# A change to a kernel

A Trainium2 kernel in raw Bass. Each change is traced through the code before it is run; then its result is given, and at the end why.

## The inputs

From the reference program:

~~~python
kernel_name = 'mk_seq_postln_d1_jaxref_r8_e239b9'
~~~

The reference program's inputs, by name, type and shape:

~~~text
L0_attn_x: float32 [4, 1024, 128]
L0_attn_W_attn: float32 [384, 128]
L0_attn_b_attn: float32 [384]
L0_attn_W_proj: float32 [128, 128]
L0_attn_b_proj: float32 [128]
L0_ffn_Wr: float32 [128, 8]
L0_ffn_br: float32 [8]
L0_ffn_W1: float32 [8, 128, 512]
L0_ffn_b1: float32 [8, 512]
L0_ffn_W2: float32 [8, 512, 128]
L0_ffn_b2: float32 [8, 128]
~~~

## The kernel

This version passes the check below. Parts that the changes do not touch are left out, as marked.

~~~python
from contextlib import ExitStack
import concourse.bass as bass
from concourse import mybir
F32 = mybir.dt.float32
BF16 = mybir.dt.bfloat16
U32 = mybir.dt.uint32
ALU = mybir.AluOpType
ACT = mybir.ActivationFunctionType
AX = mybir.AxisListType
P = 128
B, T, C = 4, 1024, 128
NH = 16
HD = C // NH
E, H = 8, 512
QUADS = 4
HQ = NH // QUADS
TILES = T // P
N = B * T
NT = N // P
BANK = 512
PARTS = 3
GRP = 32
SHIFT_ROW = PARTS * GRP
SCALE = 1.0 / HD ** 0.5
MASKED = -1.0e30
EPS = 1e-5
STACK_DMAS = 2 * PARTS * PARTS
# ... lines 28 to 46 left out
MAX_FILLS = max_fills()
GROUPS = exp_groups()
NMAX = len(MAX_FILLS)
NG = len(GROUPS)
FILLS = [HQ // g[5] for g in GROUPS]
FILL0 = [sum(FILLS[:g]) for g in range(NG)]
NEXP = sum(FILLS)
DIAG = [g for g in range(NG) if GROUPS[g][4]]
NDIAG = len(DIAG)
LAST_OF_CHUNK = [max(g for g in range(NG) if GROUPS[g][0] == c) for c in range(2)]
PT_SLOTS = 4
LAG = 2
RING = 3
AHEAD = 12
assert NMAX == NEXP
def taken_before(u, k):
    return u * NEXP + (k - RING if k >= RING else max(j for j in range(NEXP) if j % RING == k) - NEXP) + 1
# ... lines 64 to 68 left out
SIDE = [
# ... lines 70 to 75 left out
START = ["q0+", "k0+", "q1+", "k1+", "v0+", "v1+", "mt+"]
FLUSH = ["otr1-", "ont0-", "y0-", "ont1-", "y1-", "xt0-", "xt1-", "rl-"]
SIDE_BASE = [sum(len(SIDE[p]) for p in range(q)) for q in range(QUADS)]
SIDE_N = sum(len(s) for s in SIDE)
SIDE_OFF = len(START) - sum(1 for _, j in SIDE[0] if j.endswith("-"))
# ... lines 81 to 95 left out
def flush_at(job):
    last = [j for _, j in SIDE[QUADS - 1] if not absent(B - 1, QUADS - 1, j)][-1]
    return side_at(B - 1, QUADS - 1, last) + 1 + FLUSH.index(job)
def wait_apart(eng, true_by_now, *waits):
    values = [v if isinstance(v, int) else eng.to_reg(v) for _, v in waits]
    eng.wait_ge(*true_by_now)
    for (sem, _), value in zip(waits, values):
        eng.wait_ge(sem, value)
# ... lines 104 to 109 left out
def attention(nc, ctx, x, xT, ropeT, wqkvT, bqk, bv_rows, wpT, bp_rows, wr, br_rows, x1_dram, logits):
    def sb(name, shape, dt):
        return ctx.enter_context(nc.sbuf_tensor(name, shape, dt))
    def ps(name, shape, dt):
        return ctx.enter_context(nc.psum_tensor(name, shape, dt))
    def sem(name):
        return ctx.enter_context(nc.semaphore(name))
    ident = sb("ident", [P, P], F32)
# ... lines 118 to 127 left out
    minus_half = sb("minus_half", [P, TILES], F32)
# ... lines 129 to 148 left out
    stats = sb("stats", [P, TILES, 6], F32)
    mv = sb("mv", [P, TILES, 2], F32)
    var_e = sb("var_e", [P, TILES], F32)
    rstd = sb("rstd", [P, TILES], F32)
# ... lines 153 to 160 left out
    const_set = sem("const_set")
# ... lines 162 to 188 left out
    ln_step = sem("ln_step")
    var_ready = sem("var_ready")
    rstd_done = sem("rstd_done")
    x1_ready = sem("x1_ready")
    x1_out = sem("x1_out")
    NCONST = 8
    CONSTS_IN = (const_in, 16 * NCONST)
    CHUNKS = [(c, which) for c in range(T // BANK) for which in range(2)]
    block = ctx.enter_context(nc.Block())
    @block.sync
    def _(sp):
        for dst, src in ((w_qkv, wqkvT), (rope, ropeT), (b_qk, bqk), (b_v, bv_rows), (w_p, wpT), (b_p, bp_rows),
                         (w_r, wr), (b_r, br_rows)):
# ... lines 202 to 271 left out
        pool.affine_select(out=ident[:, :], in_=ident[:, :], compare_op=ALU.not_equal, fill=1.0, base=0,
                           pattern=[[-1, P]], channel_multiplier=1).then_inc(const_set, 1)
        pool.affine_select(out=causal[:, :], in_=causal[:, :], compare_op=ALU.is_ge, fill=MASKED, base=0,
                           pattern=[[-1, P]], channel_multiplier=1).then_inc(const_set, 1)
# ... lines 276 to 349 left out
        for c, which in CHUNKS:
# ... lines 351 to 693 left out
def experts_dense(nc, ctx, x1_dram, logits, w1T, w2T, b1T, b2, out):
    def sb(name, shape, dt):
        return ctx.enter_context(nc.sbuf_tensor(name, shape, dt))
    def ps(name, shape, dt):
        return ctx.enter_context(nc.psum_tensor(name, shape, dt))
    def sem(name):
        return ctx.enter_context(nc.semaphore(name))
    HC = H // P
    CT = BANK // P
    NC = NT // CT
    w1 = sb("w1", [P, E, H], F32)
    w2 = sb("w2", [P, E, HC, C], F32)
    b1 = sb("b1", [P, E, HC], F32)
    b2s = sb("b2s", [E, C], F32)
    ident = sb("ident2", [P, P], F32)
    iota_e = sb("iota_e", [P, E], F32)
    top = sb("top", [P, NT, 8], F32)
    topi = sb("topi", [P, NT, 8], U32)
    topf = sb("topf", [P, NT, 2], F32)
    diff = sb("diff", [P, NT], F32)
    ex = sb("ex", [P, NT], F32)
    den = sb("den", [P, NT], F32)
    g12 = sb("g12", [P, 2, NT], F32)
    hot = sb("hot", [P, 2, NT, E], F32)
    gates = sb("gates", [P, NT, E], F32)
    xin = sb("xin", [P, 2, CT, C], F32)
    xt = sb("xt", [P, BANK], F32)
    gt = sb("gt", [E, CT, P], F32)
    gchunk = sb("gchunk", [P, CT, E], F32)
    hid = sb("hid", [P, 2, HC, BANK], F32)
    acc = sb("acc", [P, 2, CT, C], F32)
    stats = sb("stats2", [P, CT, 6], F32)
    mv = sb("mv2", [P, CT, 2], F32)
    var_e = sb("var_e2", [P, CT], F32)
    rstd = sb("rstd2", [P, CT], F32)
    minus_half = sb("minus_half2", [P, CT], F32)
    y_out = sb("y_out", [P, 2, CT, C], F32)
    hp = [ps(f"hp{i}", [P, BANK], F32) for i in range(4)]
    yp = [ps(f"yp{i}", [P, BANK], F32) for i in range(2)]
    tp = ps("tp", [P, BANK], F32)
    bp = ps("bp", [P, BANK], F32)
    w_in = sem("w_in")
    const_set = sem("const_set2")
    x_in = [sem(f"x_in{s}") for s in range(2)]
    top_done = sem("top_done")
    gate_step = sem("gate_step")
    diff_done = sem("diff_done")
    ex_done = sem("ex_done")
    gates_done = sem("gates_done")
    chunk_gates = sem("chunk_gates")
    x_turned = sem("x_turned")
    xt_done = sem("xt_done")
    gt_full = sem("gt_full")
    gt_done = sem("gt_done")
    base_full = sem("base_full")
    acc_step = sem("acc_step")
    hp_full = sem("hp_full")
    hid_done = sem("hid_done")
    yp_full = sem("yp_full")
    yp_taken = sem("yp_taken")
    ln_step = sem("ln_step2")
    var_ready = sem("var_ready2")
    rstd_done = sem("rstd_done2")
    y_ready = sem("y_ready")
    y_stored = sem("y_stored")
    WEIGHTS_IN = (w_in, 16 * (2 + 2 * E))
    block = ctx.enter_context(nc.Block())
    @block.sync
    def _(sp):
        def load_x(c, slot):
            sp.dma_start(xin[:, slot, :, :], x1_dram[bass.ds(c * BANK, BANK), :].rearrange("(i p) c -> p i c", p=P))\
              .then_inc(x_in[slot], 16)
        load_x(0, 0)
        sp.dma_start(b1[:, :, :], b1T).then_inc(w_in, 16)
        sp.dma_start(b2s[:, :], b2).then_inc(w_in, 16)
        for e in range(E):
            sp.dma_start(w1[:, e, :], w1T[:, H * e:H * (e + 1)]).then_inc(w_in, 16)
            sp.dma_start(w2[:, e, :, :].rearrange("p k c -> p (k c)"), w2T[:, H * e:H * (e + 1)]).then_inc(w_in, 16)
        def pair(c2):
            for s in range(2):
                c = 2 * c2 + s
                if s == 0:
                    if not (isinstance(c, int) and c == 0):
                        wait_apart(sp, WEIGHTS_IN, (y_ready, c))
                    load_x(c + 1, 1)
                wait_apart(sp, WEIGHTS_IN, (y_ready, c + 1))
                sp.dma_start(out[bass.ds(c * BANK, BANK), :].rearrange("(i p) c -> p i c", p=P), y_out[:, s, :, :])\
                  .then_inc(y_stored, 16)
                if s == 1:
                    load_x((c + 1) % NC, 0)
        pair(0)
        with sp.Fori(1, NC // 2) as c2:
            pair(c2)
        sp.wait_ge(x_in[0], 16 * (NC // 2 + 1))
        sp.wait_ge(y_stored, 16 * NC)
    @block.gpsimd
    def _(pool):
        pool.memset(ident[:, :], 0.0).then_inc(const_set, 1)
        pool.memset(minus_half[:, :], -0.5).then_inc(const_set, 1)
        pool.iota(iota_e[:, :], pattern=[[1, E]], base=0, channel_multiplier=0,
                  allow_small_or_imprecise_dtypes=True).then_inc(const_set, 1)
        pool.wait_ge(const_set, 3)
        pool.affine_select(out=ident[:, :], in_=ident[:, :], compare_op=ALU.not_equal, fill=1.0, base=0,
                           pattern=[[-1, P]], channel_multiplier=1).then_inc(const_set, 1)
        with pool.Fori(0, NC) as c:
            pool.wait_ge(var_ready, c + 1)
            pool.tensor_tensor(rstd[:, :], var_e[:, :], minus_half[:, :], ALU.pow).then_inc(rstd_done, 1)
    @block.scalar
    def _(act):
        act.wait_ge(diff_done, 1)
        act.activation(ex[:, :], diff[:, :], ACT.Exp).then_inc(ex_done, 1)
        def chunk(c):
            act.wait_ge(x_turned, c + 1)
            act.activation(xt[:, :], tp[:, :], ACT.Copy).then_inc(xt_done, 1)
            for e in range(E):
                for k in range(HC):
                    act.wait_ge(hp_full, HC * (E * c + e) + k + 1)
                    if k == 0 and not (isinstance(c, int) and c == 0 and e < 2):
                        act.wait_ge(yp_full, E * c + e - 1)
                    act.activation(hid[:, e % 2, k, :], hp[k][:, :], ACT.Relu, bias=b1[:, e, k:k + 1])\
                        .then_inc(hid_done, 1)
        chunk(0)
        with act.Fori(1, NC) as c:
            chunk(c)
    @block.vector
    def _(dve):
        for i in range(NT):
            dve.max(top[:, i, :], logits[:, i, :]).then_inc(top_done, 1)
        dve.wait_ge(top_done, NT)
        dve.tensor_tensor(diff[:, :], top[:, :, 1], top[:, :, 0], ALU.subtract).then_inc(diff_done, 1)
        for i in range(NT):
            dve.max_index(topi[:, i, :], top[:, i, :], logits[:, i, :]).then_inc(top_done, 1)
        dve.wait_ge(top_done, 2 * NT)
        dve.tensor_copy(topf[:, :, :], topi[:, :, 0:2]).then_inc(gate_step, 1)
        dve.wait_ge(ex_done, 1)
        dve.tensor_scalar(den[:, :], ex[:, :], 1.0, None, ALU.add).then_inc(gate_step, 1)
        dve.wait_ge(gate_step, 2)
        dve.reciprocal(g12[:, 0, :], den[:, :]).then_inc(gate_step, 1)
        dve.wait_ge(gate_step, 3)
        dve.tensor_tensor(g12[:, 1, :], g12[:, 0, :], ex[:, :], ALU.mult).then_inc(gate_step, 1)
        dve.wait_ge(const_set, 4)
        for r in range(2):
            dve.tensor_tensor(hot[:, r, :, :], topf[:, :, r:r + 1].to_broadcast([P, NT, E]),
                              iota_e[:, :].unsqueeze(1).to_broadcast([P, NT, E]), ALU.is_equal).then_inc(gate_step, 1)
        dve.wait_ge(gate_step, 6)
        for r in range(2):
            dve.tensor_tensor(hot[:, r, :, :], hot[:, r, :, :], g12[:, r, :].unsqueeze(2).to_broadcast([P, NT, E]),
                              ALU.mult).then_inc(gate_step, 1)
        dve.wait_ge(gate_step, 8)
        dve.tensor_tensor(gates[:, :, :], hot[:, 0, :, :], hot[:, 1, :, :], ALU.add).then_inc(gates_done, 1)
        dve.wait_ge(gates_done, 1)
        def pair(c2):
            for s in range(2):
                c = 2 * c2 + s
                if not (isinstance(c, int) and c == 0):
                    dve.wait_ge(gt_full, c)
                dve.tensor_copy(gchunk[:, :, :], gates[:, bass.ds(CT * c, CT), :]).then_inc(chunk_gates, 1)
                dve.wait_ge(gt_full, c + 1)
                dve.tensor_copy(gt[:, :, :].rearrange("e i t -> e (i t)"), bp[0:E, :]).then_inc(gt_done, 1)
                dve.wait_ge(base_full, c + 1)
                dve.wait_ge(x_in[s], 16 * (c2 + 1))
                dve.tensor_tensor(acc[:, s, :, :], bp[:, :].rearrange("p (i c) -> p i c", c=C), xin[:, s, :, :],
                                  ALU.add).then_inc(acc_step, 1)
                for e in range(E):
                    dve.wait_ge(yp_full, E * c + e + 1)
                    dve.wait_ge(acc_step, (4 * E + 1) * c + 4 * e + 1)
                    for i in range(CT):
                        ins = dve.scalar_tensor_tensor(out=acc[:, s, i, :], in0=yp[e % 2][:, C * i:C * (i + 1)],
                                                       scalar=gchunk[:, i, e:e + 1], in1=acc[:, s, i, :],
                                                       op0=ALU.mult, op1=ALU.add)
                        ins.then_inc(acc_step, 1)
                dve.wait_ge(acc_step, (4 * E + 1) * (c + 1))
                for i in range(CT):
                    dve.bn_stats(stats[:, i, :], acc[:, s, i, :]).then_inc(ln_step, 1)
                wait_apart(dve, (gates_done, 1), (ln_step, 8 * c + 4))
                for i in range(CT):
                    dve.bn_aggr(mv[:, i, :], stats[:, i, :]).then_inc(ln_step, 1)
                dve.wait_ge(ln_step, 8 * c + 8)
                dve.tensor_scalar(var_e[:, :], mv[:, :, 1], EPS, None, ALU.add).then_inc(var_ready, 1)
                dve.wait_ge(rstd_done, c + 1)
                if not (isinstance(c2, int) and c2 == 0):
                    dve.wait_ge(y_stored, 16 * (c - 1))
                for i in range(CT):
                    ins = dve.tensor_scalar(y_out[:, s, i, :], acc[:, s, i, :], mv[:, i, 0:1], rstd[:, i:i + 1],
                                            ALU.subtract, ALU.mult)
                ins.then_inc(y_ready, 1)
        pair(0)
        with dve.Fori(1, NC // 2) as c2:
            pair(c2)
    @block.tensor
    def _(pe):
        pe.wait_ge(const_set, 4)
        pe.wait_ge(w_in, 16 * (2 + 2 * E))
        def pair(c2):
            for s in range(2):
                c = 2 * c2 + s
                pe.wait_ge(x_in[s], 16 * (c2 + 1))
                for i in range(CT):
                    last = pe.transpose(tp[:, P * i:P * (i + 1)], xin[:, s, i, :], ident[:, :])
                last.then_inc(x_turned, 1)
                pe.wait_ge(chunk_gates, c + 1)
                if not (isinstance(c, int) and c == 0):
                    pe.wait_ge(acc_step, (4 * E + 1) * c)
                for i in range(CT):
                    last = pe.transpose(bp[0:E, P * i:P * (i + 1)], gchunk[:, i, :], ident[:, :])
                last.then_inc(gt_full, 1)
                pe.wait_ge(gt_done, c + 1)
                for i in range(CT):
                    last = pe.matmul(bp[:, C * i:C * (i + 1)], gt[:, i, :], b2s[:, :], start=True, stop=True)
                last.then_inc(base_full, 1)
                pe.wait_ge(xt_done, c + 1)
                def up(e):
                    for k in range(HC):
                        if not (isinstance(c, int) and c == 0 and e == 0):
                            pe.wait_ge(hid_done, HC * (E * c + e) + k - 3)
                        pe.matmul(hp[k][:, :], w1[:, e, P * k:P * (k + 1)], xt[:, :], start=True, stop=True)\
                          .then_inc(hp_full, 1)
                def down(e):
                    pe.wait_ge(hid_done, HC * (E * c + e) + HC)
                    if e > 1:
                        pe.wait_ge(acc_step, (4 * E + 1) * c + 1 + 4 * (e - 1))
                    elif not (isinstance(c, int) and c == 0):
                        pe.wait_ge(acc_step, (4 * E + 1) * c)
                    for i in range(CT):
                        for k in range(HC):
                            last = pe.matmul(yp[e % 2][:, C * i:C * (i + 1)], hid[:, e % 2, k, P * i:P * (i + 1)],
                                             w2[:, e, k, :], start=k == 0, stop=k == HC - 1)
                    last.then_inc(yp_full, 1)
                up(0)
                for e in range(1, E):
                    up(e)
                    down(e - 1)
                down(E - 1)
        pair(0)
        with pe.Fori(1, NC // 2) as c2:
            pair(c2)
def program(nc, x, xT, ropeT, wqkvT, bqk, bv_rows, wpT, bp_rows, wr, br_rows, w1T, w2T, b1T, b2, out):
    x1_dram = nc.dram_tensor("x1_dram", (N, C), F32, kind="Internal").ap()
    with ExitStack() as outer:
        logits = outer.enter_context(nc.sbuf_tensor("logits", [P, NT, E], F32))
        with ExitStack() as ctx:
            attention(nc, ctx, x, xT, ropeT, wqkvT, bqk, bv_rows, wpT, bp_rows, wr, br_rows, x1_dram, logits)
        with ExitStack() as ctx:
            experts_dense(nc, ctx, x1_dram, logits, w1T, w2T, b1T, b2, out)
def rope_rows():
# ... lines 939 to 944 left out
    return np.tile(np.repeat(f, HQ, axis=0), (QUADS, 1))
def kernel(**inputs):
# ... lines 947 to 955 left out
    arrays = {
# ... lines 957 to 966 left out
        "w1T": a["L0_ffn_W1"].transpose(1, 0, 2).reshape(C, E * H),
        "w2T": a["L0_ffn_W2"].reshape(E, H // P, P, C).transpose(2, 0, 1, 3).reshape(P, E * H),
        "b1T": a["L0_ffn_b1"].reshape(E, H // P, P).transpose(2, 0, 1),
        "b2": a["L0_ffn_b2"],
# ... lines 971 to 973 left out
    args = [nc.dram_tensor(f"in_{k}", v.shape, F32, kind="ExternalInput").ap() for k, v in arrays.items()]
    out = nc.dram_tensor("out_0", (N, C), F32, kind="ExternalOutput").ap()
# ... lines 976 to 979 left out
~~~

## The check

Each version is built for the chip and then run in the instruction-level simulator with its race detector on. The run must end, and the outputs must be finite and agree with the reference within bounds. A version can fail by a data race, a semaphore race, a deadlock, NaN or inf, wrong values, a read of memory that it has not written, or a refusal by the build. The simulator fills memory that was never written with NaN and refuses most reads of bytes that still belong to an earlier tile. The race detector takes semaphore waits and drains, with what follows from them, as order. Queue order serves between TensorE's matmuls and transposes, except in the row-tile case below; on another engine it does not order a compute instruction's write after an earlier compute instruction's read, whatever the distance. It also counts as data races, when nothing orders them, two engines on one PSUM bank and 32-partition quadrant, reads included; two matmuls from different row tiles of one tiling mode into one bank and quadrant; and two Pool instructions in which different Q7 cores both read or both write the same 16 partitions, the cores being counted from each operand's start partition. A wait on an engine's compute instruction covers its earlier compute instructions. Most reads of SBUF or PSUM bytes last written under another tensor's name are refused, padding included.

## Change 1, to the kernel above

~~~diff
--- before.py
+++ after.py
@@ -4,6 +4,7 @@
 F32 = mybir.dt.float32
 BF16 = mybir.dt.bfloat16
 U32 = mybir.dt.uint32
+I32 = mybir.dt.int32
 ALU = mybir.AluOpType
 ACT = mybir.ActivationFunctionType
 AX = mybir.AxisListType
@@ -691,36 +692,174 @@
             values(4 * B - 1, 3, g)
         for job in FLUSH:
             run_side(B, 0, job, flush_at(job))
-def experts_dense(nc, ctx, x1_dram, logits, w1T, w2T, b1T, b2, out):
+CHOICES = 2
+JR = CHOICES * TILES
+BLK = 256
+BT = BLK // P
+REGION = N + BLK
+ROW = C + 2
+NBLK = 40
+NOWHERE = CHOICES * N
+HC = H // P
+WROW = H + HC * C + HC + C
+ROWS_STEP = 16 * JR
+def route(nc, ctx, x1_dram, logits, rows_dram, carry):
+    def sb(name, shape, dt):
+        return ctx.enter_context(nc.sbuf_tensor(name, shape, dt))
+    def sem(name):
+        return ctx.enter_context(nc.semaphore(name))
+    iota_e = sb("iota_e", [P, E], F32)
+    dest = sb("dest", [P, JR], F32)
+    tri = sb("tri", [P, P], BF16)
+    ones = sb("ones", [P, P], BF16)
+    lg = sb("lg", [P, TILES, E], F32)
+    top = sb("top", [P, TILES, 8], F32)
+    topi = sb("topi", [P, TILES, 8], U32)
+    topf = sb("topf", [P, JR], F32)
+    diff = sb("diff", [P, TILES], F32)
+    ex = sb("ex", [P, TILES], F32)
+    den = sb("den", [P, TILES], F32)
+    rows = sb("rows", [P, CHOICES, TILES, ROW], F32)
+    hot = sb("hot", [P, JR + 1, E], BF16)
+    place = sb("place", [P, JR, E], F32)
+    row_f = sb("row_f", [P, JR], F32)
+    row_i = sb("row_i", [P, JR], U32)
+    rank = ctx.enter_context(nc.psum_tensor("rank", [P, BANK], F32))
+    route_const = sem("route_const")
+    rows_in = sem("rows_in")
+    lg_done = sem("lg_done")
+    top_step = sem("top_step")
+    dest_step = sem("dest_step")
+    diff_done = sem("diff_done")
+    ex_done = sem("ex_done")
+    gate_step = sem("gate_step")
+    hot_done = sem("hot_done")
+    rank_full = sem("rank_full")
+    place_step = sem("place_step")
+    row_ready = sem("row_ready")
+    scattered = sem("scattered")
+    block = ctx.enter_context(nc.Block())
+    @block.sync
+    def _(sp):
+        with sp.Fori(0, B) as b:
+            sp.wait_ge(scattered, ROWS_STEP * b)
+            for r in range(CHOICES):
+                sp.dma_start(rows[:, r, :, 0:C], x1_dram[bass.ds(b * T, T), :].rearrange("(i p) c -> p i c", p=P))\
+                  .then_inc(rows_in, 16)
+    @block.gpsimd
+    def _(pool):
+        pool.iota(iota_e[:, :], pattern=[[1, E]], base=0, channel_multiplier=0,
+                  allow_small_or_imprecise_dtypes=True).then_inc(route_const, 1)
+        pool.iota(dest[:, :].rearrange("p (r i) -> p r i", r=CHOICES), pattern=[[N, CHOICES], [P, TILES]], base=0,
+                  channel_multiplier=1, allow_small_or_imprecise_dtypes=True).then_inc(route_const, 1)
+        pool.iota(carry[:, :], pattern=[[REGION, E]], base=0, channel_multiplier=0,
+                  allow_small_or_imprecise_dtypes=True).then_inc(route_const, 1)
+        pool.memset(ones[:, :], 1.0).then_inc(route_const, 1)
+        pool.memset(hot[:, 0, :], 0.0).then_inc(route_const, 1)
+        pool.wait_ge(route_const, 5)
+        pool.affine_select(out=tri[:, :], in_=ones[:, :], compare_op=ALU.is_gt, fill=0.0, base=0,
+                           pattern=[[1, P]], channel_multiplier=-1).then_inc(route_const, 1)
+        with pool.Fori(0, B) as b:
+            wait_apart(pool, (route_const, 6), (row_ready, b + 1), (rows_in, 16 * CHOICES * (b + 1)))
+            for j in range(JR):
+                pool.indirect_dma_start(rows_dram[:, :], bass.IndirectOffsetOnAxis(ap=row_i[:, j:j + 1], axis=0),
+                                        rows[:, j // TILES, j % TILES, :], None).then_inc(scattered, 16)
+        pool.wait_ge(scattered, ROWS_STEP * B)
+    @block.scalar
+    def _(act):
+        with act.Fori(0, B) as b:
+            act.wait_ge(diff_done, b + 1)
+            act.activation(ex[:, :], diff[:, :], ACT.Exp).then_inc(ex_done, 1)
+    @block.vector
+    def _(dve):
+        dve.wait_ge(route_const, 6)
+        with dve.Fori(0, B) as b:
+            dve.tensor_copy(lg[:, :, :], logits[:, bass.ds(b * TILES, TILES), :]).then_inc(lg_done, 1)
+            wait_apart(dve, (route_const, 6), (lg_done, b + 1))
+            for i in range(TILES):
+                dve.max(top[:, i, :], lg[:, i, :]).then_inc(top_step, 1)
+            dve.wait_ge(top_step, 2 * TILES * b + TILES)
+            dve.tensor_tensor(diff[:, :], top[:, :, 1], top[:, :, 0], ALU.subtract).then_inc(diff_done, 1)
+            for i in range(TILES):
+                dve.max_index(topi[:, i, :], top[:, i, :], lg[:, i, :]).then_inc(top_step, 1)
+            dve.wait_ge(top_step, 2 * TILES * (b + 1))
+            dve.tensor_copy(topf[:, :].rearrange("p (r i) -> p i r", r=CHOICES), topi[:, :, 0:CHOICES])\
+               .then_inc(gate_step, 1)
+            dve.wait_ge(gate_step, 5 * b + 1)
+            dve.tensor_tensor(hot[:, 1:, :], topf[:, :].unsqueeze(2).to_broadcast([P, JR, E]),
+                              iota_e[:, :].unsqueeze(1).to_broadcast([P, JR, E]), ALU.is_equal).then_inc(hot_done, 1)
+            dve.wait_ge(ex_done, b + 1)
+            dve.tensor_scalar(den[:, :], ex[:, :], 1.0, None, ALU.add).then_inc(gate_step, 1)
+            dve.wait_ge(scattered, ROWS_STEP * b)
+            dve.wait_ge(gate_step, 5 * b + 2)
+            dve.reciprocal(rows[:, 0, :, C], den[:, :]).then_inc(gate_step, 1)
+            dve.wait_ge(gate_step, 5 * b + 3)
+            dve.tensor_tensor(rows[:, 1, :, C], rows[:, 0, :, C], ex[:, :], ALU.mult).then_inc(gate_step, 1)
+            dve.wait_ge(dest_step, b)
+            dve.tensor_copy(rows[:, :, :, C + 1], dest[:, :].rearrange("p (r i) -> p r i", r=CHOICES))\
+               .then_inc(gate_step, 1)
+            dve.wait_ge(rank_full, b + 1)
+            dve.tensor_tensor(place[:, :, :], rank[:, 0:JR * E].rearrange("p (j e) -> p j e", e=E),
+                              carry[:, :].unsqueeze(1).to_broadcast([P, JR, E]), ALU.add).then_inc(place_step, 1)
+            dve.wait_ge(place_step, 4 * b + 1)
+            dve.tensor_tensor(place[:, :, :], place[:, :, :], hot[:, 1:, :], ALU.mult).then_inc(place_step, 1)
+            dve.tensor_tensor(carry[:, :], carry[:, :], rank[:, JR * E:(JR + 1) * E], ALU.add).then_inc(place_step, 1)
+            dve.wait_ge(place_step, 4 * b + 3)
+            dve.tensor_reduce(row_f[:, :], place[:, :, :], AX.X, ALU.add).then_inc(place_step, 1)
+            dve.wait_ge(place_step, 4 * b + 4)
+            dve.wait_ge(gate_step, 5 * b + 5)
+            dve.tensor_scalar(dest[:, :], dest[:, :], float(T), None, ALU.add).then_inc(dest_step, 1)
+            dve.tensor_copy(row_i[:, :], row_f[:, :]).then_inc(row_ready, 1)
+    @block.tensor
+    def _(pe):
+        pe.wait_ge(route_const, 6)
+        with pe.Fori(0, B) as b:
+            pe.wait_ge(hot_done, b + 1)
+            pe.matmul(rank[:, 0:(JR + 1) * E], ones[:, :], hot[:, :, :].rearrange("p j e -> p (j e)"),
+                      start=True, stop=False)
+            for s in range(2, JR + 1):
+                pe.matmul(rank[:, s * E:(JR + 1) * E], ones[:, :],
+                          hot[:, 1:JR + 2 - s, :].rearrange("p j e -> p (j e)"), start=False, stop=False)
+            pe.matmul(rank[:, 0:JR * E], tri[:, :], hot[:, 1:, :].rearrange("p j e -> p (j e)"),
+                      start=False, stop=True).then_inc(rank_full, 1)
+def experts(nc, ctx, x1_dram, rows_dram, y_dram, carry, w_all, out):
     def sb(name, shape, dt):
         return ctx.enter_context(nc.sbuf_tensor(name, shape, dt))
     def ps(name, shape, dt):
         return ctx.enter_context(nc.psum_tensor(name, shape, dt))
     def sem(name):
         return ctx.enter_context(nc.semaphore(name))
-    HC = H // P
+    SLOTS = 4
     CT = BANK // P
     NC = NT // CT
-    w1 = sb("w1", [P, E, H], F32)
-    w2 = sb("w2", [P, E, HC, C], F32)
-    b1 = sb("b1", [P, E, HC], F32)
-    b2s = sb("b2s", [E, C], F32)
+    M = N // BLK
     ident = sb("ident2", [P, P], F32)
-    iota_e = sb("iota_e", [P, E], F32)
-    top = sb("top", [P, NT, 8], F32)
-    topi = sb("topi", [P, NT, 8], U32)
-    topf = sb("topf", [P, NT, 2], F32)
-    diff = sb("diff", [P, NT], F32)
-    ex = sb("ex", [P, NT], F32)
-    den = sb("den", [P, NT], F32)
-    g12 = sb("g12", [P, 2, NT], F32)
-    hot = sb("hot", [P, 2, NT, E], F32)
-    gates = sb("gates", [P, NT, E], F32)
-    xin = sb("xin", [P, 2, CT, C], F32)
-    xt = sb("xt", [P, BANK], F32)
-    gt = sb("gt", [E, CT, P], F32)
-    gchunk = sb("gchunk", [P, CT, E], F32)
-    hid = sb("hid", [P, 2, HC, BANK], F32)
+    pad = sb("pad", [P, BT, ROW], F32)
+    first_row = sb("first_row", [P, E], F32)
+    steps_m = sb("steps_m", [P, M], F32)
+    block_no = sb("block_no", [P, NBLK], F32)
+    count = sb("count", [P, E], F32)
+    over = sb("over", [P, E, M], F32)
+    blocks = sb("blocks", [P, E], F32)
+    ends = sb("ends", [P, 2, E], F32)
+    carry_i = sb("carry_i", [P, E], I32)
+    past = sb("past", [P, NBLK, E], F32)
+    past_end = sb("past_end", [P, NBLK, E], F32)
+    expert_f = sb("expert_f", [P, NBLK], F32)
+    start_f = sb("start_f", [P, NBLK], F32)
+    used = sb("used", [P, NBLK], F32)
+    nth = sb("nth", [P, NBLK], F32)
+    row0_f = sb("row0_f", [P, NBLK], F32)
+    table = sb("table", [P, 2, NBLK], I32)
+    w = sb("w", [P, SLOTS, WROW], F32)
+    xin = sb("xin", [P, SLOTS, BT, ROW], F32)
+    dest_i = sb("dest_i", [P, SLOTS, BT], U32)
+    xt = sb("xt", [P, 2, BLK], F32)
+    hid = sb("hid", [P, 2, HC, BLK], F32)
+    y_sum = sb("y_sum", [P, 2, BT, C], F32)
+    y_gated = sb("y_gated", [P, SLOTS, BT, C], F32)
+    x_fin = sb("x_fin", [P, 2, CT, C], F32)
+    y_fin = sb("y_fin", [P, 2, CHOICES, CT, C], F32)
     acc = sb("acc", [P, 2, CT, C], F32)
     stats = sb("stats2", [P, CT, 6], F32)
     mv = sb("mv2", [P, CT, 2], F32)
@@ -730,211 +869,266 @@
     y_out = sb("y_out", [P, 2, CT, C], F32)
     hp = [ps(f"hp{i}", [P, BANK], F32) for i in range(4)]
     yp = [ps(f"yp{i}", [P, BANK], F32) for i in range(2)]
-    tp = ps("tp", [P, BANK], F32)
-    bp = ps("bp", [P, BANK], F32)
-    w_in = sem("w_in")
+    tp = [ps(f"tp{i}", [P, BANK], F32) for i in range(2)]
     const_set = sem("const_set2")
-    x_in = [sem(f"x_in{s}") for s in range(2)]
-    top_done = sem("top_done")
-    gate_step = sem("gate_step")
-    diff_done = sem("diff_done")
-    ex_done = sem("ex_done")
-    gates_done = sem("gates_done")
-    chunk_gates = sem("chunk_gates")
+    tab_step = sem("tab_step")
+    table_ready = sem("table_ready")
+    padded = sem("padded")
+    w_in = [sem(f"w_in{s}") for s in range(SLOTS)]
+    rows_in = [sem(f"block_in{s}") for s in range(SLOTS)]
     x_turned = sem("x_turned")
     xt_done = sem("xt_done")
-    gt_full = sem("gt_full")
-    gt_done = sem("gt_done")
-    base_full = sem("base_full")
-    acc_step = sem("acc_step")
     hp_full = sem("hp_full")
     hid_done = sem("hid_done")
     yp_full = sem("yp_full")
-    yp_taken = sem("yp_taken")
+    y_summed = sem("y_summed")
+    dest_done = sem("dest_done")
+    y_ready = sem("y_ready")
+    y_written = sem("y_written")
+    fin_in = [sem(f"fin_in{s}") for s in range(2)]
+    acc_step = sem("acc_step")
     ln_step = sem("ln_step2")
     var_ready = sem("var_ready2")
     rstd_done = sem("rstd_done2")
-    y_ready = sem("y_ready")
-    y_stored = sem("y_stored")
-    WEIGHTS_IN = (w_in, 16 * (2 + 2 * E))
+    out_ready = sem("out_ready")
+    out_stored = sem("out_stored")
+    PADS = 16 * (E + 1)
+    CONSTS = 6
     block = ctx.enter_context(nc.Block())
     @block.sync
     def _(sp):
-        def load_x(c, slot):
-            sp.dma_start(xin[:, slot, :, :], x1_dram[bass.ds(c * BANK, BANK), :].rearrange("(i p) c -> p i c", p=P))\
-              .then_inc(x_in[slot], 16)
-        load_x(0, 0)
-        sp.dma_start(b1[:, :, :], b1T).then_inc(w_in, 16)
-        sp.dma_start(b2s[:, :], b2).then_inc(w_in, 16)
+        sp.wait_ge(table_ready, 1)
         for e in range(E):
-            sp.dma_start(w1[:, e, :], w1T[:, H * e:H * (e + 1)]).then_inc(w_in, 16)
-            sp.dma_start(w2[:, e, :, :].rearrange("p k c -> p (k c)"), w2T[:, H * e:H * (e + 1)]).then_inc(w_in, 16)
-        def pair(c2):
+            row = sp.value_load(carry_i[0:1, e:e + 1], min_val=REGION * e, max_val=REGION * e + N)
+            sp.dma_start(rows_dram[bass.ds(row, BLK), :].rearrange("(j p) c -> p j c", p=P), pad[:, :, :])\
+              .then_inc(padded, 16)
+        sp.dma_start(rows_dram[REGION * E:REGION * E + BLK, :].rearrange("(j p) c -> p j c", p=P), pad[:, :, :])\
+          .then_inc(padded, 16)
+        def load(i, s):
+            wrow = sp.value_load(table[0:1, 0, bass.ds(i, 1)], min_val=0, max_val=P * (E - 1))
+            sp.dma_start(w[:, s, :], w_all[bass.ds(wrow, P), :]).then_inc(w_in[s], 16)
+            row = sp.value_load(table[0:1, 1, bass.ds(i, 1)], min_val=0, max_val=REGION * E)
+            if isinstance(i, int) and i == 0:
+                sp.wait_ge(padded, PADS)
+            sp.dma_start(xin[:, s, :, :], rows_dram[bass.ds(row, BLK), :].rearrange("(j p) c -> p j c", p=P))\
+              .then_inc(rows_in[s], 16)
+        for s in range(SLOTS):
+            load(s, s)
+        with sp.Fori(1, NBLK // SLOTS) as g:
+            for s in range(SLOTS):
+                sp.wait_ge(y_ready, SLOTS * (g - 1) + s + 1)
+                load(SLOTS * g + s, s)
+        def load_fin(c, slot):
+            src = bass.ds(c * BANK, BANK)
+            sp.dma_start(x_fin[:, slot, :, :], x1_dram[src, :].rearrange("(i p) c -> p i c", p=P))\
+              .then_inc(fin_in[slot], 16)
+            for r in range(CHOICES):
+                sp.dma_start(y_fin[:, slot, r, :, :],
+                             y_dram[bass.ds(c * BANK + r * N, BANK), :].rearrange("(i p) c -> p i c", p=P))\
+                  .then_inc(fin_in[slot], 16)
+        sp.wait_ge(y_written, 16 * BT * NBLK)
+        load_fin(0, 0)
+        load_fin(1, 1)
+        def store(c, s):
+            sp.wait_ge(out_ready, c + 1)
+            sp.dma_start(out[bass.ds(c * BANK, BANK), :].rearrange("(i p) c -> p i c", p=P), y_out[:, s, :, :])\
+              .then_inc(out_stored, 16)
+        with sp.Fori(0, NC // 2 - 1) as c2:
             for s in range(2):
                 c = 2 * c2 + s
-                if s == 0:
-                    if not (isinstance(c, int) and c == 0):
-                        wait_apart(sp, WEIGHTS_IN, (y_ready, c))
-                    load_x(c + 1, 1)
-                wait_apart(sp, WEIGHTS_IN, (y_ready, c + 1))
-                sp.dma_start(out[bass.ds(c * BANK, BANK), :].rearrange("(i p) c -> p i c", p=P), y_out[:, s, :, :])\
-                  .then_inc(y_stored, 16)
-                if s == 1:
-                    load_x((c + 1) % NC, 0)
-        pair(0)
-        with sp.Fori(1, NC // 2) as c2:
-            pair(c2)
-        sp.wait_ge(x_in[0], 16 * (NC // 2 + 1))
-        sp.wait_ge(y_stored, 16 * NC)
+                store(c, s)
+                load_fin(c + 2, s)
+        for s in range(2):
+            store(NC - 2 + s, s)
+        sp.wait_ge(out_stored, 16 * NC)
     @block.gpsimd
     def _(pool):
+        pool.iota(first_row[:, :], pattern=[[REGION, E]], base=0, channel_multiplier=0,
+                  allow_small_or_imprecise_dtypes=True).then_inc(const_set, 1)
+        pool.iota(steps_m[:, :], pattern=[[BLK, M]], base=0, channel_multiplier=0,
+                  allow_small_or_imprecise_dtypes=True).then_inc(const_set, 1)
+        pool.iota(block_no[:, :], pattern=[[1, NBLK]], base=0, channel_multiplier=0,
+                  allow_small_or_imprecise_dtypes=True).then_inc(const_set, 1)
+        pool.memset(minus_half[:, :], -0.5).then_inc(const_set, 1)
+        pool.memset(pad[:, :, :], 0.0).then_inc(const_set, 1)
         pool.memset(ident[:, :], 0.0).then_inc(const_set, 1)
-        pool.memset(minus_half[:, :], -0.5).then_inc(const_set, 1)
-        pool.iota(iota_e[:, :], pattern=[[1, E]], base=0, channel_multiplier=0,
-                  allow_small_or_imprecise_dtypes=True).then_inc(const_set, 1)
-        pool.wait_ge(const_set, 3)
+        pool.wait_ge(const_set, 6)
+        pool.memset(pad[:, :, C + 1:C + 2], float(NOWHERE)).then_inc(const_set, 1)
         pool.affine_select(out=ident[:, :], in_=ident[:, :], compare_op=ALU.not_equal, fill=1.0, base=0,
                            pattern=[[-1, P]], channel_multiplier=1).then_inc(const_set, 1)
+        with pool.Fori(0, NBLK // SLOTS) as g:
+            for s in range(SLOTS):
+                wait_apart(pool, (const_set, 8), (y_ready, SLOTS * g + s + 1))
+                for j in range(BT):
+                    pool.indirect_dma_start(y_dram[:, :], bass.IndirectOffsetOnAxis(ap=dest_i[:, s, j:j + 1], axis=0),
+                                            y_gated[:, s, j, :], None,
+                                            bounds_check=NOWHERE - 1, oob_is_err=False).then_inc(y_written, 16)
         with pool.Fori(0, NC) as c:
             pool.wait_ge(var_ready, c + 1)
             pool.tensor_tensor(rstd[:, :], var_e[:, :], minus_half[:, :], ALU.pow).then_inc(rstd_done, 1)
     @block.scalar
     def _(act):
-        act.wait_ge(diff_done, 1)
-        act.activation(ex[:, :], diff[:, :], ACT.Exp).then_inc(ex_done, 1)
-        def chunk(c):
-            act.wait_ge(x_turned, c + 1)
-            act.activation(xt[:, :], tp[:, :], ACT.Copy).then_inc(xt_done, 1)
-            for e in range(E):
-                for k in range(HC):
-                    act.wait_ge(hp_full, HC * (E * c + e) + k + 1)
-                    if k == 0 and not (isinstance(c, int) and c == 0 and e < 2):
-                        act.wait_ge(yp_full, E * c + e - 1)
-                    act.activation(hid[:, e % 2, k, :], hp[k][:, :], ACT.Relu, bias=b1[:, e, k:k + 1])\
-                        .then_inc(hid_done, 1)
-        chunk(0)
-        with act.Fori(1, NC) as c:
-            chunk(c)
+        def take_x(i, s):
+            act.wait_ge(x_turned, i + 1)
+            act.activation(xt[:, s % 2, :], tp[s % 2][:, 0:BLK], ACT.Copy).then_inc(xt_done, 1)
+        def take_hidden(i, s):
+            for k in range(HC):
+                if k % 2 == 0:
+                    act.wait_ge(hp_full, 2 * i + k // 2 + 1)
+                act.activation(hid[:, s % 2, k, :], hp[2 * (s % 2) + k // 2][:, BLK * (k % 2):BLK * (k % 2 + 1)],
+                               ACT.Relu, bias=w[:, s, H + HC * C + k:H + HC * C + k + 1]).then_inc(hid_done, 1)
+        take_x(0, 0)
+        with act.Fori(0, NBLK // SLOTS - 1) as g:
+            for s in range(SLOTS):
+                i = SLOTS * g + s
+                take_x(i + 1, s + 1)
+                take_hidden(i, s)
+        for s in range(SLOTS):
+            i = NBLK - SLOTS + s
+            if s < SLOTS - 1:
+                take_x(i + 1, s + 1)
+            take_hidden(i, s)
     @block.vector
     def _(dve):
-        for i in range(NT):
-            dve.max(top[:, i, :], logits[:, i, :]).then_inc(top_done, 1)
-        dve.wait_ge(top_done, NT)
-        dve.tensor_tensor(diff[:, :], top[:, :, 1], top[:, :, 0], ALU.subtract).then_inc(diff_done, 1)
-        for i in range(NT):
-            dve.max_index(topi[:, i, :], top[:, i, :], logits[:, i, :]).then_inc(top_done, 1)
-        dve.wait_ge(top_done, 2 * NT)
-        dve.tensor_copy(topf[:, :, :], topi[:, :, 0:2]).then_inc(gate_step, 1)
-        dve.wait_ge(ex_done, 1)
-        dve.tensor_scalar(den[:, :], ex[:, :], 1.0, None, ALU.add).then_inc(gate_step, 1)
-        dve.wait_ge(gate_step, 2)
-        dve.reciprocal(g12[:, 0, :], den[:, :]).then_inc(gate_step, 1)
-        dve.wait_ge(gate_step, 3)
-        dve.tensor_tensor(g12[:, 1, :], g12[:, 0, :], ex[:, :], ALU.mult).then_inc(gate_step, 1)
-        dve.wait_ge(const_set, 4)
-        for r in range(2):
-            dve.tensor_tensor(hot[:, r, :, :], topf[:, :, r:r + 1].to_broadcast([P, NT, E]),
-                              iota_e[:, :].unsqueeze(1).to_broadcast([P, NT, E]), ALU.is_equal).then_inc(gate_step, 1)
-        dve.wait_ge(gate_step, 6)
-        for r in range(2):
-            dve.tensor_tensor(hot[:, r, :, :], hot[:, r, :, :], g12[:, r, :].unsqueeze(2).to_broadcast([P, NT, E]),
-                              ALU.mult).then_inc(gate_step, 1)
-        dve.wait_ge(gate_step, 8)
-        dve.tensor_tensor(gates[:, :, :], hot[:, 0, :, :], hot[:, 1, :, :], ALU.add).then_inc(gates_done, 1)
-        dve.wait_ge(gates_done, 1)
-        def pair(c2):
+        dve.wait_ge(const_set, 8)
+        dve.tensor_tensor(count[:, :], carry[:, :], first_row[:, :], ALU.subtract).then_inc(tab_step, 1)
+        dve.tensor_copy(carry_i[:, :], carry[:, :]).then_inc(tab_step, 1)
+        dve.wait_ge(tab_step, 2)
+        dve.tensor_tensor(over[:, :, :], count[:, :].unsqueeze(2).to_broadcast([P, E, M]),
+                          steps_m[:, :].unsqueeze(1).to_broadcast([P, E, M]), ALU.is_gt).then_inc(tab_step, 1)
+        dve.wait_ge(tab_step, 3)
+        dve.tensor_reduce(blocks[:, :], over[:, :, :], AX.X, ALU.add).then_inc(tab_step, 1)
+        dve.wait_ge(tab_step, 4)
+        dve.tensor_copy(ends[:, 0, :], blocks[:, :]).then_inc(tab_step, 1)
+        at = 5
+        for n in range(3):
+            src, dst, by = n % 2, 1 - n % 2, 1 << n
+            dve.wait_ge(tab_step, at)
+            dve.tensor_copy(ends[:, dst, 0:by], ends[:, src, 0:by]).then_inc(tab_step, 1)
+            dve.tensor_tensor(ends[:, dst, by:], ends[:, src, by:], ends[:, src, :E - by], ALU.add)\
+               .then_inc(tab_step, 1)
+            at += 2
+        dve.wait_ge(tab_step, at)
+        blocks_shape = [P, NBLK, E]
+        dve.tensor_tensor(past[:, :, :], block_no[:, :].unsqueeze(2).to_broadcast(blocks_shape),
+                          ends[:, 1, :].unsqueeze(1).to_broadcast(blocks_shape), ALU.is_ge).then_inc(tab_step, 1)
+        dve.wait_ge(tab_step, at + 1)
+        dve.tensor_tensor(past_end[:, :, :], past[:, :, :], ends[:, 1, :].unsqueeze(1).to_broadcast(blocks_shape),
+                          ALU.mult).then_inc(tab_step, 1)
+        dve.tensor_reduce(expert_f[:, :], past[:, :, :], AX.X, ALU.add).then_inc(tab_step, 1)
+        dve.wait_ge(tab_step, at + 3)
+        dve.tensor_reduce(start_f[:, :], past_end[:, :, :], AX.X, ALU.max).then_inc(tab_step, 1)
+        dve.tensor_scalar(used[:, :], expert_f[:, :], float(E), float(BLK), ALU.is_lt, ALU.mult).then_inc(tab_step, 1)
+        dve.tensor_scalar(table[:, 0, :], expert_f[:, :], float(E - 1), float(P), ALU.min, ALU.mult)\
+           .then_inc(tab_step, 1)
+        dve.wait_ge(tab_step, at + 6)
+        dve.tensor_tensor(nth[:, :], block_no[:, :], start_f[:, :], ALU.subtract).then_inc(tab_step, 1)
+        dve.wait_ge(tab_step, at + 7)
+        dve.tensor_tensor(nth[:, :], nth[:, :], used[:, :], ALU.mult).then_inc(tab_step, 1)
+        dve.tensor_scalar(row0_f[:, :], expert_f[:, :], float(REGION), None, ALU.mult).then_inc(tab_step, 1)
+        dve.wait_ge(tab_step, at + 9)
+        dve.tensor_tensor(table[:, 1, :], row0_f[:, :], nth[:, :], ALU.add).then_inc(table_ready, 1)
+        def finish(g, i, s):
+            if not (isinstance(g, int) and g == 0):
+                dve.wait_ge(y_written, 16 * BT * (i - SLOTS + 1))
+            dve.wait_ge(rows_in[s], 16 * (g + 1))
+            dve.tensor_copy(dest_i[:, s, :], xin[:, s, :, C + 1]).then_inc(dest_done, 1)
+            dve.wait_ge(yp_full, i + 1)
+            dve.tensor_tensor(y_sum[:, s % 2, :, :], yp[s % 2][:, 0:BT * C].rearrange("p (j c) -> p j c", c=C),
+                              w[:, s, H + HC * C + HC:].unsqueeze(1).to_broadcast([P, BT, C]), ALU.add)\
+               .then_inc(y_summed, 1)
+            dve.wait_ge(y_summed, i + 1)
+            dve.wait_ge(dest_done, i + 1)
+            dve.tensor_tensor(y_gated[:, s, :, :], y_sum[:, s % 2, :, :],
+                              xin[:, s, :, C:C + 1].to_broadcast([P, BT, C]), ALU.mult).then_inc(y_ready, 1)
+        for s in range(SLOTS):
+            finish(0, s, s)
+        with dve.Fori(1, NBLK // SLOTS) as g:
+            for s in range(SLOTS):
+                finish(g, SLOTS * g + s, s)
+        def chunk(c2, c, s):
+            dve.wait_ge(fin_in[s], 16 * (1 + CHOICES) * (c2 + 1))
+            dve.tensor_tensor(acc[:, s, :, :], x_fin[:, s, :, :], y_fin[:, s, 0, :, :], ALU.add).then_inc(acc_step, 1)
+            dve.wait_ge(acc_step, 2 * c + 1)
+            dve.tensor_tensor(acc[:, s, :, :], acc[:, s, :, :], y_fin[:, s, 1, :, :], ALU.add).then_inc(acc_step, 1)
+            dve.wait_ge(acc_step, 2 * c + 2)
+            for k in range(CT):
+                dve.bn_stats(stats[:, k, :], acc[:, s, k, :]).then_inc(ln_step, 1)
+            wait_apart(dve, (const_set, 8), (ln_step, 8 * c + 4))
+            for k in range(CT):
+                dve.bn_aggr(mv[:, k, :], stats[:, k, :]).then_inc(ln_step, 1)
+            dve.wait_ge(ln_step, 8 * c + 8)
+            dve.tensor_scalar(var_e[:, :], mv[:, :, 1], EPS, None, ALU.add).then_inc(var_ready, 1)
+            dve.wait_ge(rstd_done, c + 1)
+            if not (isinstance(c2, int) and c2 == 0):
+                dve.wait_ge(out_stored, 16 * (c - 1))
+            for k in range(CT):
+                ins = dve.tensor_scalar(y_out[:, s, k, :], acc[:, s, k, :], mv[:, k, 0:1], rstd[:, k:k + 1],
+                                        ALU.subtract, ALU.mult)
+            ins.then_inc(out_ready, 1)
+        for s in range(2):
+            chunk(0, s, s)
+        with dve.Fori(1, NC // 2) as c2:
             for s in range(2):
-                c = 2 * c2 + s
-                if not (isinstance(c, int) and c == 0):
-                    dve.wait_ge(gt_full, c)
-                dve.tensor_copy(gchunk[:, :, :], gates[:, bass.ds(CT * c, CT), :]).then_inc(chunk_gates, 1)
-                dve.wait_ge(gt_full, c + 1)
-                dve.tensor_copy(gt[:, :, :].rearrange("e i t -> e (i t)"), bp[0:E, :]).then_inc(gt_done, 1)
-                dve.wait_ge(base_full, c + 1)
-                dve.wait_ge(x_in[s], 16 * (c2 + 1))
-                dve.tensor_tensor(acc[:, s, :, :], bp[:, :].rearrange("p (i c) -> p i c", c=C), xin[:, s, :, :],
-                                  ALU.add).then_inc(acc_step, 1)
-                for e in range(E):
-                    dve.wait_ge(yp_full, E * c + e + 1)
-                    dve.wait_ge(acc_step, (4 * E + 1) * c + 4 * e + 1)
-                    for i in range(CT):
-                        ins = dve.scalar_tensor_tensor(out=acc[:, s, i, :], in0=yp[e % 2][:, C * i:C * (i + 1)],
-                                                       scalar=gchunk[:, i, e:e + 1], in1=acc[:, s, i, :],
-                                                       op0=ALU.mult, op1=ALU.add)
-                        ins.then_inc(acc_step, 1)
-                dve.wait_ge(acc_step, (4 * E + 1) * (c + 1))
-                for i in range(CT):
-                    dve.bn_stats(stats[:, i, :], acc[:, s, i, :]).then_inc(ln_step, 1)
-                wait_apart(dve, (gates_done, 1), (ln_step, 8 * c + 4))
-                for i in range(CT):
-                    dve.bn_aggr(mv[:, i, :], stats[:, i, :]).then_inc(ln_step, 1)
-                dve.wait_ge(ln_step, 8 * c + 8)
-                dve.tensor_scalar(var_e[:, :], mv[:, :, 1], EPS, None, ALU.add).then_inc(var_ready, 1)
-                dve.wait_ge(rstd_done, c + 1)
-                if not (isinstance(c2, int) and c2 == 0):
-                    dve.wait_ge(y_stored, 16 * (c - 1))
-                for i in range(CT):
-                    ins = dve.tensor_scalar(y_out[:, s, i, :], acc[:, s, i, :], mv[:, i, 0:1], rstd[:, i:i + 1],
-                                            ALU.subtract, ALU.mult)
-                ins.then_inc(y_ready, 1)
-        pair(0)
-        with dve.Fori(1, NC // 2) as c2:
-            pair(c2)
+                chunk(c2, 2 * c2 + s, s)
     @block.tensor
     def _(pe):
-        pe.wait_ge(const_set, 4)
-        pe.wait_ge(w_in, 16 * (2 + 2 * E))
-        def pair(c2):
-            for s in range(2):
-                c = 2 * c2 + s
-                pe.wait_ge(x_in[s], 16 * (c2 + 1))
-                for i in range(CT):
-                    last = pe.transpose(tp[:, P * i:P * (i + 1)], xin[:, s, i, :], ident[:, :])
-                last.then_inc(x_turned, 1)
-                pe.wait_ge(chunk_gates, c + 1)
-                if not (isinstance(c, int) and c == 0):
-                    pe.wait_ge(acc_step, (4 * E + 1) * c)
-                for i in range(CT):
-                    last = pe.transpose(bp[0:E, P * i:P * (i + 1)], gchunk[:, i, :], ident[:, :])
-                last.then_inc(gt_full, 1)
-                pe.wait_ge(gt_done, c + 1)
-                for i in range(CT):
-                    last = pe.matmul(bp[:, C * i:C * (i + 1)], gt[:, i, :], b2s[:, :], start=True, stop=True)
-                last.then_inc(base_full, 1)
-                pe.wait_ge(xt_done, c + 1)
-                def up(e):
-                    for k in range(HC):
-                        if not (isinstance(c, int) and c == 0 and e == 0):
-                            pe.wait_ge(hid_done, HC * (E * c + e) + k - 3)
-                        pe.matmul(hp[k][:, :], w1[:, e, P * k:P * (k + 1)], xt[:, :], start=True, stop=True)\
-                          .then_inc(hp_full, 1)
-                def down(e):
-                    pe.wait_ge(hid_done, HC * (E * c + e) + HC)
-                    if e > 1:
-                        pe.wait_ge(acc_step, (4 * E + 1) * c + 1 + 4 * (e - 1))
-                    elif not (isinstance(c, int) and c == 0):
-                        pe.wait_ge(acc_step, (4 * E + 1) * c)
-                    for i in range(CT):
-                        for k in range(HC):
-                            last = pe.matmul(yp[e % 2][:, C * i:C * (i + 1)], hid[:, e % 2, k, P * i:P * (i + 1)],
-                                             w2[:, e, k, :], start=k == 0, stop=k == HC - 1)
-                    last.then_inc(yp_full, 1)
-                up(0)
-                for e in range(1, E):
-                    up(e)
-                    down(e - 1)
-                down(E - 1)
-        pair(0)
-        with pe.Fori(1, NC // 2) as c2:
-            pair(c2)
-def program(nc, x, xT, ropeT, wqkvT, bqk, bv_rows, wpT, bp_rows, wr, br_rows, w1T, w2T, b1T, b2, out):
+        def turn(g, i, s):
+            pe.wait_ge(rows_in[s], 16 * (g + 1))
+            for j in range(BT):
+                ins = pe.transpose(tp[s % 2][:, P * j:P * (j + 1)], xin[:, s, j, 0:C], ident[:, :])
+            ins.then_inc(x_turned, 1)
+        def up(g, i, s):
+            pe.wait_ge(w_in[s], 16 * (g + 1))
+            pe.wait_ge(xt_done, i + 1)
+            if not (isinstance(i, int) and i < 2):
+                pe.wait_ge(hid_done, HC * (i - 1))
+            for k in range(HC):
+                ins = pe.matmul(hp[2 * (s % 2) + k // 2][:, BLK * (k % 2):BLK * (k % 2 + 1)],
+                                w[:, s, P * k:P * (k + 1)], xt[:, s % 2, :], start=True, stop=True)
+                if k % 2:
+                    ins.then_inc(hp_full, 1)
+        def down(i, s):
+            pe.wait_ge(hid_done, HC * (i + 1))
+            if not (isinstance(i, int) and i < 2):
+                pe.wait_ge(y_summed, i - 1)
+            for j in range(BT):
+                for k in range(HC):
+                    ins = pe.matmul(yp[s % 2][:, C * j:C * (j + 1)], hid[:, s % 2, k, P * j:P * (j + 1)],
+                                    w[:, s, H + C * k:H + C * (k + 1)], start=k == 0, stop=k == HC - 1)
+            ins.then_inc(yp_full, 1)
+        def step(g, s):
+            i = SLOTS * g + s
+            if s < SLOTS - 1:
+                turn(g, i + 1, s + 1)
+            elif not (isinstance(g, int) and g == NBLK // SLOTS - 1):
+                turn(g + 1, i + 1, 0)
+            up(g, i, s)
+            if not (isinstance(i, int) and i == 0):
+                down(i - 1, (s - 1) % SLOTS)
+        pe.wait_ge(const_set, 8)
+        turn(0, 0, 0)
+        for s in range(SLOTS):
+            step(0, s)
+        with pe.Fori(1, NBLK // SLOTS - 1) as g:
+            for s in range(SLOTS):
+                step(g, s)
+        for s in range(SLOTS):
+            step(NBLK // SLOTS - 1, s)
+        down(NBLK - 1, SLOTS - 1)
+def program(nc, x, xT, ropeT, wqkvT, bqk, bv_rows, wpT, bp_rows, wr, br_rows, w_all, out):
     x1_dram = nc.dram_tensor("x1_dram", (N, C), F32, kind="Internal").ap()
+    rows_dram = nc.dram_tensor("rows_dram", (REGION * E + BLK, ROW), F32, kind="Internal").ap()
+    y_dram = nc.dram_tensor("y_dram", (CHOICES * N, C), F32, kind="Internal").ap()
     with ExitStack() as outer:
         logits = outer.enter_context(nc.sbuf_tensor("logits", [P, NT, E], F32))
+        carry = outer.enter_context(nc.sbuf_tensor("carry", [P, E], F32))
         with ExitStack() as ctx:
             attention(nc, ctx, x, xT, ropeT, wqkvT, bqk, bv_rows, wpT, bp_rows, wr, br_rows, x1_dram, logits)
         with ExitStack() as ctx:
-            experts_dense(nc, ctx, x1_dram, logits, w1T, w2T, b1T, b2, out)
+            route(nc, ctx, x1_dram, logits, rows_dram, carry)
+        with ExitStack() as ctx:
+            experts(nc, ctx, x1_dram, rows_dram, y_dram, carry, w_all, out)
 def rope_rows():
     import numpy as np
     theta = (np.float32(1.0) / np.float32(10000.0) ** (
@@ -964,10 +1158,12 @@
         "bp_rows": np.broadcast_to(a["L0_attn_b_proj"], (P, C)),
         "wr": a["L0_ffn_Wr"],
         "br_rows": np.broadcast_to(a["L0_ffn_br"], (P, E)),
-        "w1T": a["L0_ffn_W1"].transpose(1, 0, 2).reshape(C, E * H),
-        "w2T": a["L0_ffn_W2"].reshape(E, H // P, P, C).transpose(2, 0, 1, 3).reshape(P, E * H),
-        "b1T": a["L0_ffn_b1"].reshape(E, H // P, P).transpose(2, 0, 1),
-        "b2": a["L0_ffn_b2"],
+        "w_all": np.concatenate([
+            a["L0_ffn_W1"],
+            a["L0_ffn_W2"].reshape(E, HC, P, C).transpose(0, 2, 1, 3).reshape(E, P, HC * C),
+            a["L0_ffn_b1"].reshape(E, HC, P).transpose(0, 2, 1),
+            np.broadcast_to(a["L0_ffn_b2"][:, None, :], (E, P, C)),
+        ], axis=2).reshape(E * P, WROW),
     }
     arrays = {k: np.ascontiguousarray(v) for k, v in arrays.items()}
     nc = bacc.Bacc("TRN2", target_bir_lowering=False, num_devices=1)
~~~

### Trace

1. The hunks in order.
 - `I32` is added.
 - `experts_dense` is replaced by `route`, which has one PSUM bank `rank`, outer tensor `carry`, DRAM `rows_dram`, and semaphores `route_const` to `scattered`.
 - `experts` is new: four slots of `w`, `xin`, `dest_i` and `y_gated`, two of `xt`, `hid` and `y_sum`, PSUM hp×4, yp×2, tp×2, and a final pass with `x_fin`, `y_fin` and `out_ready`.
 - `program` gets `rows_dram`, `y_dram` and `carry`.
 - `kernel` packs `w_all`.

2. Constants: JR=16, BLK=256, BT=2, REGION=4352, ROW=130, NBLK=40, NOWHERE=8192, M=16, WROW=512+512+4+128=1156. `w_all` is (1024, 1156). W1 is (E,128,512) and W2 becomes (E,P,4·128). The slices `P*k`, `H+C*k`, `H+HC*C+k` and `H+HC*C+HC:` match that packing.

3. Is the rank sum right? `hot` slot 0 is zero and slot j+1 is tile j. The first matmul puts hot[b] in block b over 136 columns. Trip s=2 adds hot[1:16] to blocks 2..16, and s=16 adds hot[1:2] to block 16. Block b therefore holds hot[1]+…+hot[b], the total of the earlier tiles. `tri` keeps m-k>0, a strict prefix, over blocks 0..15. Only the first matmul has `start=True`; it clears the bank's bits and sets them on all 136 columns, so the rest add. Block 16 is the batch total on every partition, which updates `carry` correctly.

4. Loop-carried order in `route`.
 - `hot` is rewritten in trip b+1 after `rank_full` b+1 and `place_step` 4b+4.
 - PE rewrites `rank` only after `hot_done` b+2, behind those same DVE waits.
 - `rows` columns C and C+1, and `row_i`, come after `scattered` 256·b.
 - `row_ready` follows `gate_step` 5b+5, so both extra columns are there.
 - `dest` moves after 5b+5 and is read after `dest_step` b.
 - `ex` is rewritten by ACT only after the next `diff_done`, and DVE had waited past its read.
 - `row_f` is read by the last copy; the next trip's `gate_step` waits cover it.

 SP loads trip b+1 after all 256(b+1) scatter increments, and Pool waits for all 32(b+1) of `rows_in`. Neither count can be filled by a later trip. All of this closes.

5. Are rows unique and in range? Place is carry + rank, times one-hot, summed, all integers below 2^24. An expert gets at most 4096 rows. `dest` is r·4096 + b·1024 + 128·i + p, and `float(T)` advances it. The final load reads `c * BANK + r * N` with the same (i p) order.

6. Table by count. `tab_step` reaches 5 before the scan. The scan runs 0→1, 1→0, 0→1 with by=1,2,4 and ends at 11 with the result in `ends[:, 1]`. `past` is 12, `past_end` 13, `expert_f` 14 (at+3). The next three reach 17 (at+6), `nth` 18, then 20 (at+9). Every wait matches. Blocks used are at most 39, under 40. An unused block gives expert_f=8, used=0, row 34816 and weight row 896, both inside the value limits.

7. Could a block read unwritten DRAM? For count n, pads cover n..n+255 and blocks end at 256·ceil(n/256) ≤ n+255. The spare block at REGION·E is padded too. With n=4096 the pad ends exactly at the next region. The first row load waits `padded` 144 = 16·9. The scatters ended before via Pool's `scattered` wait. Pad x is 0, gate 0, destination 8192, which `bounds_check=NOWHERE - 1` drops. `pad` itself is set by two memsets with `const_set` 6 between, and DVE's wait for 8 precedes `table_ready`, which SP waits on. No NaN path is left here.

8. PE and ACT pipeline, i=5 (g=1, s=1).
 - `turn` 6 writes tp[0]. PE had waited `xt_done` 5 in `up` 4, so ACT's read for block 4 is done.
 - `up` 5 waits `hid_done` 16, blocks 0..3, and writes hp[2], hp[3], last read for block 3.
 - ACT reads a bank after its odd-k increment, when both halves are written. The second `start=True` clears bits, not data, and nothing accumulates there later.
 - `down` 4 waits `hid_done` 20 and `y_summed` 3, freeing yp[0] from block 2.
 - ACT's hid[1] for block 5 follows `hp_full` 11, which PE issued after `down` 3.
 - ACT's xt[0] for block 6 follows its full `hp_full` wait for block 4.

 On the last trip g=9, s=3, no `turn`; `down(39, 3)` closes. PSUM is 4+2+2=8 banks.

9. Slot reuse by SP: `load` of block i waits `y_ready` i-3, covering block i-4. DVE's `y_ready` follows `yp_full`, so PE has read `w` and `xin`, ACT has read the bias, and DVE has read the destination, gate and b2. Each slot has its own `w_in` and `rows_in`, one load in flight each. Waiting cycle? Block 4 needs block 0 finished, which PE does at step 1. None.

10. DVE and Pool: `finish` i waits `y_written` 32(i-3) before rewriting `dest_i[s]` and `y_gated[s]`. Can other increments fill that? At i=8 it asks 160, blocks 0..4, while Pool may have issued blocks 5..7 on the same semaphore. The Trainium skill says two DMAs in flight on one semaphore can let such a wait pass early. That is a real question. The passing kernel waits `y_stored` 16·(c-1) after its `x_in[s]` wait, so the detector accepts same-issuer completions in that form on SP. Whether it does for Pool's indirect copies is not shown by the printed lines. This stays the largest risk, not a finding.

11. `y_sum[s % 2]` at i is read by `y_gated` i-2; the `y_summed` i wait in the previous block covers that. `y_dram` rows are written once each, and SP waits 1280 = 16·2·40 before reading them.

12. Final pass: `fin_in[s]` gets 48 per load, matching 16·3·(c2+1). `load_fin(c+2, s)` follows `out_ready` c+1. `acc_step` is 2 per chunk and `ln_step` 8. Loads reach chunk 7 at c=5. `out_stored` 16(c-1) has the shape of the former `y_stored` wait. `var_e` and `rstd` alternate through `var_ready` and `rstd_done` as before.

13. Legality: Pool touches only SBUF; iota, memset and affine_select are ordinary there. Matmul pairs are bf16/bf16 and fp32/fp32. PSUM outputs are fp32. DVE's two SBUF inputs start at partition 0. The large tensors of `experts` come to roughly 60 KiB, and the three block contexts are released in turn.

14. Weighing: values, counts and coverage close everywhere traced. The riskiest new access is the rewrite of `dest_i`/`y_gated` behind the shared `y_written`; `dve.wait_ge(y_written, 16 * BT * (i - SLOTS + 1))` closes it only if completions on Pool's queue are taken in issue order. A semaphore race is the main alternative; the expectation is a pass.

Verdict before the run: it passes the check (chance of passing: 70 in 100).

### Result

The version failed with a semaphore race.

~~~text
SemaphoreRace: DVE (I-8351) waits for semaphore $170 y_written >= 32, which can be met by Pool (I-7476) (incremented it to 16), Pool (I-7479) (incremented it to 32) and also by Pool (I-7496) (incremented it to 80), Pool (I-7499) (incremented it to 96): on hardware the wait may pass after either.
~~~

## Trying a fix

DVE's wait for `y_written` >= 32 is the one in `finish` for block 4, before `dest_i` and `y_gated` of slot 0 are rewritten. It means block 0's two Pool copies, which bring the count to 16 and 32. Pool's increments to 80 and 96 are block 2's. Its copies need only `y_ready` 3, so they may be in flight with block 0's, ordered after neither the wait nor the counted increments. Step 10 asked this without deciding it. The change's shared `y_written` sets it off. This repair leaves only the awaited block's copies able to fill the count: each slot gets its own semaphore, which keeps all four slots in flight. `out_stored` also shares one count: store c-1 may be out while chunk c waits for store c-2. It is split too.

~~~diff
--- before.py
+++ after.py
@@ -885,5 +885,5 @@
     dest_done = sem("dest_done")
     y_ready = sem("y_ready")
-    y_written = sem("y_written")
+    y_written = [sem(f"y_written{s}") for s in range(SLOTS)]
     fin_in = [sem(f"fin_in{s}") for s in range(2)]
     acc_step = sem("acc_step")
@@ -892,5 +892,5 @@
     rstd_done = sem("rstd_done2")
     out_ready = sem("out_ready")
-    out_stored = sem("out_stored")
+    out_stored = [sem(f"out_stored{s}") for s in range(2)]
     PADS = 16 * (E + 1)
     CONSTS = 6
@@ -927,5 +927,6 @@
                              y_dram[bass.ds(c * BANK + r * N, BANK), :].rearrange("(i p) c -> p i c", p=P))\
                   .then_inc(fin_in[slot], 16)
-        sp.wait_ge(y_written, 16 * BT * NBLK)
+        for s in range(SLOTS):
+            sp.wait_ge(y_written[s], 16 * BT * (NBLK // SLOTS))
         load_fin(0, 0)
         load_fin(1, 1)
@@ -933,5 +934,5 @@
             sp.wait_ge(out_ready, c + 1)
             sp.dma_start(out[bass.ds(c * BANK, BANK), :].rearrange("(i p) c -> p i c", p=P), y_out[:, s, :, :])\
-              .then_inc(out_stored, 16)
+              .then_inc(out_stored[s], 16)
         with sp.Fori(0, NC // 2 - 1) as c2:
             for s in range(2):
@@ -941,5 +942,6 @@
         for s in range(2):
             store(NC - 2 + s, s)
-        sp.wait_ge(out_stored, 16 * NC)
+        for s in range(2):
+            sp.wait_ge(out_stored[s], 16 * (NC // 2))
     @block.gpsimd
     def _(pool):
@@ -963,5 +965,5 @@
                     pool.indirect_dma_start(y_dram[:, :], bass.IndirectOffsetOnAxis(ap=dest_i[:, s, j:j + 1], axis=0),
                                             y_gated[:, s, j, :], None,
-                                            bounds_check=NOWHERE - 1, oob_is_err=False).then_inc(y_written, 16)
+                                            bounds_check=NOWHERE - 1, oob_is_err=False).then_inc(y_written[s], 16)
         with pool.Fori(0, NC) as c:
             pool.wait_ge(var_ready, c + 1)
@@ -1031,5 +1033,5 @@
         def finish(g, i, s):
             if not (isinstance(g, int) and g == 0):
-                dve.wait_ge(y_written, 16 * BT * (i - SLOTS + 1))
+                dve.wait_ge(y_written[s], 16 * BT * g)
             dve.wait_ge(rows_in[s], 16 * (g + 1))
             dve.tensor_copy(dest_i[:, s, :], xin[:, s, :, C + 1]).then_inc(dest_done, 1)
@@ -1062,5 +1064,5 @@
             dve.wait_ge(rstd_done, c + 1)
             if not (isinstance(c2, int) and c2 == 0):
-                dve.wait_ge(out_stored, 16 * (c - 1))
+                dve.wait_ge(out_stored[s], 16 * c2)
             for k in range(CT):
                 ins = dve.tensor_scalar(y_out[:, s, k, :], acc[:, s, k, :], mv[:, k, 0:1], rstd[:, k:k + 1],
~~~

For trip g, `y_written[s]` needs 32·g, and Pool issues the next copies of that slot only after the `y_ready` that follows the wait, so no later increment can fill it. `out_stored[s]` closes alike with 16·c2. The final counts are 320 on each of four semaphores and 64 on each of two. Four more semaphores should fit. The main remaining risk is a fault in the later blocks or the final pass that the early stop hid. Chance of passing: 80 in 100.

The patched version passed the check.

The run confirms that the patch cures the reported race and shows no further fault; the patched version was not run on a chip. Each slot's wait now asks for everything issued on its own semaphore. Nothing of the change is given up, and no overlap is lost. That the check needs the `out_stored` split is not proven. Its four hunks also remove that shared count.

## Why change 1 failed

The Trainium skill's DMA page decides it: two DMAs in flight on one semaphore can fill a wait meant for the first; its advice is one semaphore per in-flight slot. Nothing protected these lines before: `experts_dense` had no scatters and no `y_written`. A chip could be harmed (not run): increments from engines that are ahead can pass the wait while another still reads slot 0 of `y_gated`, which DVE then overwrites.

The trace in hindsight. Step 10 asked the deciding question and left it open. It found the exact pair of facts, then set them aside: "so the detector accepts same-issuer completions in that form on SP", and called it "the largest risk, not a finding". It let a passing SP store wait weigh against the skill's rule it had just cited. `y_stored` counted plain copies issued by SP; `y_written` counts indirect copies issued by Pool. The printed lines do not show why the checker accepted the first, so it proves nothing for the second.

Asking the question at the first reuse, with blocks 1 to 3 free to be issued on `y_ready` alone, would have shown the race. Step 9 had noted the contrast: each slot has its own `w_in` and `rows_in`, with one load in flight.

Step 14 names the condition, completions "taken in issue order", but its expectation of a pass is false: the skill says that nothing orders DMAs across the 16 engines. Step 12 closed `out_stored` by likeness to `y_stored`. The patched version splits it by slot, so its pass does not settle whether the check would have accepted the shared form.

To carry over. When DMAs that drain a ring of buffers share a semaphore, compare each reuse wait with every DMA that may already be issued on it. An increment that the wait does not count is safe if it is ordered after the wait or after the increments that the wait counts; here block 2's were ordered after neither, and could meet the wait early.
